# A change to a kernel

A Trainium2 kernel in raw Bass for eight cores. Each change is traced through the code before it is run; then its result is given, and at the end why.

## The inputs

From the reference program:

~~~python
kernel_name = 'mk_conv_seq_d2_conv_nchw64_r2_8c1685'
~~~

The reference program's inputs, by name, type and shape, before any split over the cores:

~~~text
x: float32 [32, 32, 32, 32]
L0_conv_pe_g: float32 [32]
L0_conv_pe_b: float32 [32]
L0_conv_norm1_g: float32 [2, 32]
L0_conv_norm1_b: float32 [2, 32]
L0_conv_qkv_w: float32 [2, 32, 96]
L0_conv_qkv_b: float32 [2, 96]
L0_conv_proj_w: float32 [2, 32, 32]
L0_conv_proj_b: float32 [2, 32]
L0_conv_rpb: float32 [2, 225, 8]
L0_conv_norm2_g: float32 [2, 32]
L0_conv_norm2_b: float32 [2, 32]
L0_conv_fc1_w: float32 [2, 32, 64]
L0_conv_fc1_b: float32 [2, 64]
L0_conv_fc2_w: float32 [2, 64, 32]
L0_conv_fc2_b: float32 [2, 32]
L1_conv_Wg: float32 [16, 32]
L1_conv_bg: float32 [16]
L1_conv_Wz: float32 [32, 16]
L1_conv_bz: float32 [32]
~~~

## The kernel

This version passes the check below. Parts that the changes do not touch are left out, as marked.

~~~python
from contextlib import ExitStack
import numpy as np
import concourse.bass as bass
from concourse import mybir
F32 = mybir.dt.float32
F32R = mybir.dt.float32r
ACT = mybir.ActivationFunctionType
ALU = mybir.AluOpType
AX_X = mybir.AxisListType.X
P = 128
CORES = 8
C, SIDE = 32, 32
QUAD = P // C
IMGS = QUAD
TOK = SIDE * SIDE
WS, SHIFT, NH = 8, 4, 8
HD = C // NH
WTOK = WS * WS
SCALE = HD ** -0.5
HID = 2 * C
CI = C // 2
EPS = 1e-5
HALF = 512
HALVES = TOK // HALF
UNITS0 = (SIDE // WS) * (SIDE // (2 * WS))
GCOL = 32
EXP_AND_LN, GELU = 6, 10
def shape_constants():
    p = np.arange(P)
    f = np.float32
# ... lines 31 to 44 stand in the diff
    cols["head8"] = ((p[:, None] % C) // HD == np.arange(NH)[None]).astype(f)
    x = p % 32
# ... lines 47 to 54 left out
    for r in range(P):
        j, half, t, h = r // 64, r // 32 % 2, r % 32 // NH, r % NH
# ... lines 57 to 88 left out
    at, spans = 0, {}
# ... lines 90 to 100 left out
    cols = {"pe_g": images(w["pe_g"]), "pe_b": images(w["pe_b"])}
    for b in range(2):
        for name, key, at in (("n1g", "norm1_g", 0), ("n1b", "norm1_b", 0), ("n2g", "norm2_g", 0), ("n2b", "norm2_b", 0),
                              ("qb", "qkv_b", 0), ("kb", "qkv_b", C), ("vb", "qkv_b", 2 * C), ("pb", "proj_b", 0),
                              ("f2b", "fc2_b", 0), ("f1b0_", "fc1_b", 0), ("f1b1_", "fc1_b", C)):
# ... lines 106 to 120 left out
    table = w["rpb"].transpose(0, 2, 1)
# ... lines 122 to 125 left out
def build(nc, x, consts, spans, weights, places, biases, out):
    ctx = ExitStack()
    with ctx:
        def sb(name, shape, dt=F32, where=ctx):
            return where.enter_context(nc.sbuf_tensor(name, shape, dt))
        def sem(name):
            return ctx.enter_context(nc.semaphore(name))
        ps = ctx.enter_context(nc.psum_tensor("ps", [P, 8, HALF], F32))
        xa = sb("xa", [P, TOK])
        xb = sb("xb", [P, TOK])
        cst = sb("cst", [P, consts.shape[1]])
        def const(name):
            return cst[:, spans[name][0]:spans[name][1]]
        ident, centre = const("ident"), const("centre")
# ... lines 140 to 142 left out
        def v(name):
            return wts[:, places[name][0]:places[name][1]]
        byq = sb("byq", [P, 2, NH * WTOK])
# ... lines 146 to 159 stand in the diff
        wg1 = sb("wg1", [P, GCOL])
        wghi = sb("wghi", [P, GCOL], F32R)
# ... lines 162 to 175 left out
        nd2 = sb("nd2", [P, 2, 2 * P])
        rcp = sb("rcp", [P, 2, P])
# ... lines 178 to 185 stand in the diff
        qx = sb("qx", [P, 2, 2, NH, WTOK])
# ... lines 187 to 191 left out
        hn = sb("hn", [P, TOK])
# ... lines 193 to 204 left out
        s_const = sem("s_const")
        s_x = [sem(f"s_x{h}") for h in range(HALVES)]
        s_wts, s_rest, s_bm, s_biask = (
            sem("s_wts"), sem("s_rest"), sem("s_bm"), [sem(f"s_biask{b}") for b in range(2)])
        p_set, p_mask, s_onehot, s_ind, s_gw, s_bq0, s_bk0 = [sem(n) for n in (
# ... lines 210 to 219 stand in the diff
        (n_hi, n_lo, n_mx, n_red, n_m8, n_mt, n_cr, n_g, n_gv, n_s, n_exp, n_pv, n_y, n_z, n_nd, n_rcp, n_tmp,
         n_res, n_zero) = [sem("n_" + n) for n in (
             "hi lo mx red m8 mt cr g gv s exp pv y z nd rcp tmp res zero".split())]
        n_ops = [sem(f"n_ops{i}") for i in range(QUAD)]
        n_c = [sem(f"n_c{u}") for u in range(HALVES * IMGS)]
        n_first = [sem(f"n_first{n}") for n in range(2)]
        n_xq = [sem(f"n_xq{u}") for u in range(HALVES * IMGS)]
        n_out = [sem(f"n_out{n}") for n in range(2)]
        def after(eng, signal, count):
            if count > 0:
                eng.wait_ge(signal, count)
# ... lines 231 to 329 stand in the diff
                return [(0, WS, WS * it)]
            if it < SIDE // WS - 1:
                return [(0, WS, WS * it + SHIFT)]
            return [(0, SHIFT, SIDE - SHIFT), (SHIFT, SHIFT, 0)]
# ... lines 334 to 346 stand in the diff
                return None
            it, k = divmod(u % UNITS0, 2)
# ... lines 349 to 355 left out
        def att_tensor(pe, u0, n, mlp, ahead, src):
            blk = u0 // n
            end = u0 + n
            def values(u, b, keyed):
                pe.wait_ge(a_hs, u + 1)
                pe.wait_ge(a_k32, keyed)
                after(pe, a_vx, u)
                nc.tensor.matmul(ps[:, 0, P:2 * P], hs[:, u % 3, :], wv[:, blk].rearrange("p i c -> p (i c)"),
                                 start=True, stop=True).then_inc(a_v, 1)
# ... lines 365 to 371 stand in the diff
                                 start=True, stop=True).then_inc(a_qk, 1)
            def max_scores(u, b, at):
# ... lines 374 to 421 left out
            def project(u, b, valued):
                pe.wait_ge(a_ots, u + 1)
                pe.wait_ge(a_vx, valued)
                if not last_of_block(u):
                    after(pe, a_res, u)
                for w in range(2):
                    for i in range(IMGS):
# ... lines 429 to 469 stand in the diff
                    max_scores(u + 1, 1 - b, 2)
                if u > u0:
                    denominators(u - 1, 1 - b)
# ... lines 473 to 489 stand in the diff
            end = u0 + n
            def queries(u, b):
# ... lines 492 to 494 left out
                nc.scalar.activation(q32[:, b], pq, ACT.Identity, bias=fold(blk, 0)).then_inc(a_q32, 1)
# ... lines 496 to 501 left out
            def max_queries(u, b):
                act.wait_ge(a_q32, u + 1)
                after(act, a_mx, 4 * u - 4)
                for a in range(2):
                    for j in range(2):
                        r = slice(64 * a + C * j, 64 * a + C * j + C)
                        op = nc.scalar.activation(pairs(qm, b, a)[r, :, j], q32[r, b], ACT.Copy)
                op.then_inc(a_qm, 1)
# ... lines 510 to 513 left out
            def values(u, b):
                act.wait_ge(a_v, u + 1)
                after(act, a_pv, u - 1)
                for w in range(2):
                    r = slice(64 * w, 64 * w + 64)
                    for e in range(2):
                        at = 8 * e + HD * w
                        op = nc.scalar.activation(
                            vx[r, b].rearrange("p i (g e) c -> p i g e c", e=2)[:, :, :, e, at:at + HD],
                            pvv[r, :, :, e], ACT.Copy)
                op.then_inc(a_vx, 1)
            def sums_copy(u, b):
                act.wait_ge(a_pv, u + 1)
                after(act, a_ots, u - 1)
                nc.scalar.activation(nd[:, b].rearrange("p i n -> p (i n)"), po, ACT.Copy).then_inc(a_nd, 1)
            def invert_sums(u, b):
                act.wait_ge(a_den, u + 1)
                after(act, a_rden, u)
                nc.scalar.activation(lden[:], pdn, ACT.Ln).then_inc(a_ld, 1)
                act.wait_ge(a_ld, u + 1)
                after(act, a_ots, u - 1)
                nc.scalar.activation(rden[:, b].rearrange("p i n -> p (i n)"), lden[:], ACT.Exp, scale=-1.0)\
# ... lines 536 to 554 stand in the diff
                    queries(u + 2, b)
                    keys(u + 2, b)
                if u > u0:
                    invert_sums(u - 1, 1 - b)
                if u + 1 < end:
# ... lines 560 to 573 stand in the diff
            end = u0 + n
            def spread(u, b):
                dve.wait_ge(a_q32, u + 1)
                after(dve, a_s, 4 * u - 4)
                nc.vector.tensor_tensor(
                    qx[:, b], q32[:, b].unsqueeze(2).broadcast_to([P, 2, NH, WTOK]),
                    head8.unsqueeze(1).unsqueeze(3).broadcast_to([P, 2, NH, WTOK]), ALU.mult).then_inc(a_qx, 1)
# ... lines 581 to 593 left out
            def max_spread(u, b):
# ... lines 595 to 598 left out
                nc.vector.tensor_tensor(mxx[:, b].rearrange("p h (s n) -> p (h s) n", s=2),
                                        mrow[:, b].unsqueeze(1).broadcast_to([P, 2 * NH, 32]),
                                        const("hsel").unsqueeze(2).broadcast_to([P, 2 * NH, 32]),
                                        ALU.mult).then_inc(a_mxx, 1)
            def residual(u):
                it, b = divmod(u - u0, 2)
                dve.wait_ge(a_pr, u + 1)
                for w in range(2):
                    window = ppr(u)[:, w, :].rearrange("p (r s) -> p r s", s=WS)
                    for r, count, y in strip(blk, it):
                        at = rows[:, y:y + count, 16 * b + 8 * w:16 * b + 8 * w + 8]
                        op = nc.vector.scalar_tensor_tensor(at, window[:, r:r + count], fold(blk, 3), at,
                                                            ALU.add, ALU.add)
# ... lines 612 to 646 stand in the diff
            blk = u0 // n
            def stage(u, it, keyed):
                pool.wait_ge(s_norm[half_of(blk, u)], norm + 1)
# ... lines 650 to 700 left out
        def pool_settle(pool, op):
            pool_steps[0] += 1
# ... lines 703 to 709 stand in the diff
            return mm
        def fold_tensor(blk):
            nc.tensor.matmul(pfold(blk)[:, 16:16 + C], const("sel")[0:C, :], v(f"rp{blk}")[0:C, :], start=True, stop=True)
            for c in range(3):
                fold_product(blk, c, v(f"rq{blk}")[0:C, c * C:(c + 1) * C], v(f"n1b{blk}")[0:C])
            for f in range(2):
# ... lines 716 to 725 stand in the diff
            for c, name in ((1, "kb"), (2, "vb"), (4, "f1b0_"), (5, "f1b1_")):
# ... lines 727 to 748 stand in the diff
                for e in range(2):
# ... lines 750 to 753 left out
        def attention_onehots(dve):
# ... lines 755 to 757 left out
            for a in range(2):
                other = slice(64 - 64 * a, 128 - 64 * a)
# ... lines 760 to 763 left out
        def bias_masked(kind):
            to, plain = bmq[:, kind], byq[:, 1].rearrange("p (h m) -> p h m", h=NH)
# ... lines 766 to 769 left out
        def bias_high(act):
            act.wait_ge(s_byk, 64)
            nc.scalar.activation(bst[:], byk[:], ACT.Copy).then_inc(s_byhi, 1)
        def bias_low(dve):
            dve.wait_ge(s_byhi, 1)
# ... lines 775 to 786 stand in the diff
                to = kbx[other].rearrange("p b (w a) h m -> p b a w (h m)", a=2)[:, b, a, ws]
                biases_of = bmq[other, kind].rearrange("p h m -> p (h m)").unsqueeze(1)\
                    .broadcast_to([64, ws.stop - ws.start, NH * WTOK])
                sp.dma_start(to.bitcast(F32), biases_of.bitcast(F32)).then_inc(s_biask[b], 16)
# ... lines 791 to 798 left out
        def split(dve, h):
# ... lines 800 to 818 left out
        py = ps[:, 6, :]
# ... lines 820 to 837 left out
        def nl_tensor(pe):
            def max_scores(m):
                i, s = divmod(m, 2 * BLOCKS)
                if s == 0:
                    pe.wait_ge(n_ops[i], OPERANDS)
                if m in (AHEAD, BLOCKS):
                    for signal in n_first:
                        pe.wait_ge(signal, 1 + m // BLOCKS)
# ... lines 846 to 853 stand in the diff
                after(pe, n_cr, u)
# ... lines 855 to 857 left out
            def values(i):
                pe.wait_ge(n_cr, 2 * i + 1)
                for m in range(BLOCKS):
                    mm = nc.tensor.matmul(pg[:, m, :], lop[:, i, m * P:(m + 1) * P], gw[:], start=True, stop=True)
                mm.then_inc(n_g, 1)
# ... lines 863 to 878 left out
            def finish(u):
# ... lines 880 to 884 left out
                for o, w in ((pnum, v("wz")), (pden, const("den"))):
                    for q in range(QUAD):
                        mm = nc.tensor.matmul(o[C * q:C * q + C, :], w, ys[:, u % 2, q * P:(q + 1) * P],
                                              start=True, stop=True)
                mm.then_inc(n_z, 1)
            def rest():
                for step in range(STEPS):
                    e = step - LEAD
                    if AHEAD <= step < SCORES:
                        max_scores(step)
                    if AHEAD <= step < LEAD:
                        keep_clock(6, 1)
                    if 0 <= e < SCORES:
                        exp_scores(e)
                    if (q := one_of(e - SUMS_LAG - QUEUED + 1, QUEUED, 2 * PARTS)) is not None:
                        sums(q // 2, q % 2)
                    if (u := one_of(step - ROWS_AT, BLOCKS, PARTS)) is not None:
# ... lines 902 to 907 left out
        def add_tokens(engine, u):
            t = tmp[:, u % 2, :].rearrange("p (y x) -> p y x", x=SIDE)
            own = xq[:, u, :].rearrange("p (y x) -> p y x", x=SIDE)
            for x0, x1 in ((0, SIDE - SHIFT), (SIDE - SHIFT, SIDE)):
                tx = (x0 + SHIFT) % SIDE
# ... lines 913 to 928 left out
            def invert_sums(u, part):
                at = part * P // 2
                if part == 0:
                    dve.wait_ge(n_nd, u + 1)
                    after(dve, n_tmp, u - 1)
                nc.vector.reciprocal(rcp[:, u % 2, at:at + P // 2], nd2[:, u % 2, P + at:P + at + P // 2])\
                    .then_inc(n_rcp, 1)
# ... lines 936 to 1052 left out
        def _(sp):
            sp.dma_start(cst[:, 0:FIRST_CONSTS], consts[:, 0:FIRST_CONSTS]).then_inc(s_const, 16)
            sp.dma_start(wts[:], weights).then_inc(s_wts, 16)
            sp.dma_start(cst[:, FIRST_CONSTS:], consts[:, FIRST_CONSTS:]).then_inc(s_rest, 16)
            for n in range(2):
                for r in range(2):
# ... lines 1059 to 1064 stand in the diff
            bias_rows(sp, 0, slice(0, 2), PLAIN)
            bias_rows(sp, 1, slice(0, 1), PLAIN)
            bias_rows(sp, 1, slice(1, 2), RIGHT)
            sp.wait_ge(a_mx, 4 * (TOTAL - 3))
            bias_rows(sp, 0, slice(0, 2), BELOW)
            sp.wait_ge(a_mx, 4 * (TOTAL - 2))
# ... lines 1071 to 1073 left out
            for n in range(2):
                sp.wait_ge(n_out[n], 16 * QUAD * PARTS // 2)
        @block.gpsimd
        def _(pool):
# ... lines 1078 to 1086 stand in the diff
                pool.wait_ge(a_kb, 2 * min(u + 3, UNITS0))
# ... lines 1088 to 1093 stand in the diff
            pool.wait_ge(s_gw, 1)
            def rows_beside(u):
                tile, i = ((lop, 1.0), (rop, 0.0))[u % 2], u // 2
                if i < IMGS:
                    pool.wait_ge(a_kb, 2 * min(UNITS0 + u + 3, 2 * UNITS0))
                    pool.wait_ge(a_hs, min(UNITS0 + u + 4, 2 * UNITS0))
                    pool.wait_ge(a_ots, UNITS0 + max(u - 1, 0))
                    nc.gpsimd.memset(tile[0][3 * C:P, i].bitcast(F32), tile[1]).then_inc(n_zero, 1)
                    pool.wait_ge(n_zero, u + 1)
            att_pool(pool, UNITS0, UNITS0, xa, 3, rows_beside)
            nl_pool(pool)
# ... lines 1105 to 1172 stand in the diff
            max_scores_ahead, rest = nl_tensor(pe)
            for m in range(AHEAD - 1):
                max_scores_ahead(m)
            contract(pe, 1, 1)
            max_scores_ahead(AHEAD - 1)
            keep_clock(7, 10)
            rest()
        @block.scalar
        def _(act):
            x_q = x.rearrange("i c h w -> (i c) (h w)")
            for h in range(HALVES):
                act.dma_start(half_cols(xa, h), x_q[:, h * HALF:(h + 1) * HALF]).then_inc(s_x[h], 16)
            for r in range(2):
# ... lines 1186 to 1230 stand in the diff
            table(EXP_AND_LN)
            for h in range(HALVES):
                act.wait_ge(s_mres[h], 2)
            nl_scalar(act)
        @block.vector
        def _(dve):
# ... lines 1237 to 1264 stand in the diff
            mlp_residual(dve, 1, 1)
# ... lines 1266 to 1288 left out
~~~

## The check

Each version is built for the chip and then run in the instruction-level simulator with its race detector on. The run must end, and the outputs must be finite and agree with the reference within bounds. A version can fail by a data race, a semaphore race, a deadlock, NaN or inf, wrong values, a read of memory that it has not written, or a refusal by the build. The simulator fills memory that was never written with NaN and refuses most reads of bytes that still belong to an earlier tile. The race detector takes semaphore waits and drains, with what follows from them, as order. Queue order serves between TensorE's matmuls and transposes, except in the row-tile case below; on another engine it does not order a compute instruction's write after an earlier compute instruction's read, whatever the distance. It also counts as data races, when nothing orders them, two engines on one PSUM bank and 32-partition quadrant, reads included; two matmuls from different row tiles of one tiling mode into one bank and quadrant; and two Pool instructions in which different Q7 cores both read or both write the same 16 partitions, the cores being counted from each operand's start partition. A wait on an engine's compute instruction covers its earlier compute instructions. Most reads of SBUF or PSUM bytes last written under another tensor's name are refused, padding included.

## Change 1, to the kernel above

~~~diff
--- before.py
+++ after.py
@@ -31,14 +31,7 @@
     cols = {}
     same = (p[:, None] // C == p[None, :] // C).astype(f)
     cols["centre"] = np.eye(P, dtype=f) - same / f(C)
-    varsel = np.zeros((P, C), f)
-    varsel[p, p // C] = f(1) / f(C)
-    cols["varsel"] = varsel
-    spread = np.zeros((P, QUAD, QUAD, C), f)
-    for t in range(QUAD):
-        for i in range(QUAD):
-            spread[C * t + i, t, i] = 1
-    cols["spread"] = spread.reshape(P, QUAD * P)
+    cols["share"] = np.full((P, C), f(1) / f(C))
     cols["eps"] = np.full((P, 1), EPS, f)
     cols["onehot"] = np.tile(np.eye(WTOK, dtype=f), (2, 2))
     cols["img4"] = (p[:, None] // C == np.arange(QUAD)[None]).astype(f)
@@ -146,14 +139,13 @@
         byk = sb("byk", [P, 2, NH * WTOK])
         bmq = sb("bmq", [P, 4, NH, WTOK], F32R)
         bst = sb("bst", [P, 2, NH * WTOK], F32R)
-        sc1 = sb("sc1", [P, 2, 3 * C])
-        sc2 = sb("sc2", [P, 2, HID])
+        byr = sb("byr", [P, NH * WTOK], F32R)
+        gained = sb("gained", [P, 2, 3 * C + HID])
+        level = sb("level", [P, 2, 3 * C + HID])
         wq = sb("wq", [P, 2, QUAD, C])
         wk = sb("wk", [P, 2, QUAD, C])
         wv = sb("wv", [P, 2, QUAD, C])
         wp = sb("wp", [P, 2, 2, C])
-        w1 = sb("w1", [P, 2, 2, QUAD, C])
-        w2 = sb("w2", [P, 2, 2, QUAD, C])
         folds = sb("folds", [P, 2, 6])
         def fold(blk, c):
             return folds[:, blk, c:c + 1]
@@ -178,8 +170,8 @@
         tmp = sb("tmp", [P, 2, P])
         res = sb("res", [P, 2, P // SIDE, SIDE])
         sq = sb("sq", [P, HALVES, HALF])
-        sd = sb("sd", [P, HALVES, P])
-        rs = sb("rs", [P, HALVES, P])
+        lnv = sb("lnv", [P, HALVES, HALF])
+        rs = sb("rs", [P, HALVES, HALF])
         ge = sb("ge", [P, 2, 2, HALF])
         qm = sb("qm", [P, 2, 4, 2, WTOK], F32R)
         kbx = sb("kbx", [P, 2, 4, NH, WTOK], F32R)
@@ -210,10 +202,10 @@
             "p_set", "p_mask", "s_onehot", "s_ind", "s_gw", "s_bq0", "s_bk0")]
         s_byk, s_byhi, s_bst = sem("s_byk"), sem("s_byhi"), sem("s_bst")
         s_foldmm, s_fold, s_set = sem("s_foldmm"), sem("s_fold"), sem("s_set")
-        s_wset = sem("s_wset")
-        (s_cen, s_kept, s_sq, s_var, s_sd, s_rstd, s_bc, s_norm, s_aff, s_f1, s_gelu, s_f2, s_mres) = [
+        s_wset, s_gain, s_lvl, s_level, s_byr = [sem(n) for n in "s_wset s_gain s_lvl s_level s_byr".split()]
+        (s_cen, s_al, s_sq, s_var, s_ln, s_rstd, s_norm, s_aff, s_f1, s_gelu, s_half, s_f2, s_mres) = [
             [sem(f"s_{n}{h}") for h in range(HALVES)]
-            for n in "cen kept sq var sd rstd bc norm aff f1 gelu f2 mres".split()]
+            for n in "cen al sq var ln rstd norm aff f1 gelu half f2 mres".split()]
         (a_hs, a_qk, a_v, a_q32, a_k32, a_qm, a_kb, a_qx, a_vx, a_mx, a_red, a_mt, a_mxx, a_s, a_exp,
          a_pv, a_nd, a_den, a_ld, a_rden, a_ots, a_pr, a_res, a_kbd) = [sem("a_" + n) for n in (
              "hs qk v q32 k32 qm kb qx vx mx red mt mxx s exp pv nd den ld rden ots pr res kbd".split())]
@@ -231,99 +223,117 @@
         def units(n, body):
             for i in range(n):
                 body(i // 2, i % 2, lambda off: 0 <= i + off < n)
-        varsel = const("varsel")
-        spread = const("spread").rearrange("p (t n) -> p t n", t=QUAD)
+        share = const("share")
         def half_cols(t, h):
             return t[:, h * HALF:(h + 1) * HALF]
         def turned(h):
             first = h * HALF + SHIFT * SIDE
             count = min(HALF, TOK - first)
             return [(first, count, 0)] + [(0, HALF - count, count)] * (count < HALF)
-        def token_half(n, h):
-            return turned(h) if n == 4 else [(h * HALF, HALF, 0)]
-        def norm_banks(n, h):
-            if h == 0 and n in (2, 4):
-                return 2, 2, 2
-            if (n, h) == (3, 0):
-                return 1, 7, 4
-            if (n, h) == (3, 1):
-                return 6, 6, 6
-            return 2 * h, 2 * h + 1, 4 + h
-        def pcen(n, h):
-            return ps[:, norm_banks(n, h)[0], :]
-        def pvar(n, h):
-            return ps[:, norm_banks(n, h)[1], 0:P]
-        def pbc(n, h):
-            return ps[:, norm_banks(n, h)[2], :]
+        centres = ps[:, 4:8, 0:P]
+        spreads = ps[:, 4:8, P:2 * P]
+        def quarter(n, h, j):
+            return (h * HALF + j * P + (SHIFT * SIDE if n == 4 else 0)) % TOK
         def centred(pe, n, h, src):
-            for first, count, to in token_half(n, h):
-                mm = nc.tensor.matmul(pcen(n, h)[:, to:to + count], centre, src[:, first:first + count], start=True, stop=True)
+            for j in range(QUAD):
+                at = quarter(n, h, j)
+                for i in range(QUAD):
+                    r = slice(C * i, C * i + C)
+                    mm = nc.tensor.matmul(centres[C * j:C * j + C, i], centre[r, r], src[r, at:at + P], start=True, stop=True)
             mm.then_inc(s_cen[h], 1)
         def variances(pe, n, h):
             pe.wait_ge(s_sq[h], n + 1)
-            for t in range(QUAD):
-                mm = nc.tensor.matmul(pvar(n, h)[C * t:C * t + C], varsel, sq[:, h, t * P:(t + 1) * P],
-                                      start=True, stop=True)
+            for i in range(QUAD):
+                for j in range(QUAD):
+                    r = slice(C * j, C * j + C)
+                    mm = nc.tensor.matmul(spreads[C * i:C * i + C, j], share[r], sq[r, h, i * P:(i + 1) * P],
+                                          start=True, stop=True)
             mm.then_inc(s_var[h], 1)
-        def factors(pe, n, h):
-            pe.wait_ge(s_rstd[h], n + 1)
-            for t in range(QUAD):
-                mm = nc.tensor.matmul(pbc(n, h)[:, t * P:(t + 1) * P], spread[:, t], rs[:, h], start=True, stop=True)
-            mm.then_inc(s_bc[h], 1)
+        def aligned(h):
+            return ps[:, 2 + h, :]
+        def centred_aligned(pe, h):
+            nc.tensor.matmul(aligned(h), centre, half_cols(xa, h), start=True, stop=True).then_inc(s_al[h], 1)
         def keep_clock(bank, n):
             for _ in range(n):
                 nc.tensor.matmul(ps[:, bank, 0:P], centre, centre, start=True, stop=True)
         def squares(act, n, h):
             act.wait_ge(s_cen[h], n + 1)
-            nc.scalar.activation(sq[:, h], pcen(n, h), ACT.Square).then_inc(s_sq[h], 1)
+            nc.scalar.activation(sq[:, h].rearrange("p (i t) -> p i t", i=QUAD), centres, ACT.Square).then_inc(s_sq[h], 1)
         def deviations(act, n, h):
             act.wait_ge(s_var[h], n + 1)
-            nc.scalar.activation(sd[:, h], pvar(n, h), ACT.Ln, bias=const("eps")).then_inc(s_sd[h], 1)
-            act.wait_ge(s_sd[h], n + 1)
-            nc.scalar.activation(rs[:, h], sd[:, h], ACT.Exp, scale=-0.5).then_inc(s_rstd[h], 1)
-        def kept(act, n, h, dst):
-            act.wait_ge(s_cen[h], n + 1)
-            nc.scalar.activation(half_cols(dst, h), pcen(n, h), ACT.Copy).then_inc(s_kept[h], 1)
-        def normalised(dve, n, h, dst):
-            dve.wait_ge(s_bc[h], n + 1)
-            dve.wait_ge(s_kept[h], n + 1)
-            nc.vector.tensor_tensor(half_cols(dst, h), half_cols(dst, h), pbc(n, h), ALU.mult).then_inc(s_norm[h], 1)
+            nc.scalar.activation(lnv[:, h].rearrange("p (j t) -> p j t", j=QUAD), spreads, ACT.Ln,
+                                 bias=const("eps")).then_inc(s_ln[h], 1)
+            act.wait_ge(s_ln[h], n + 1)
+            after(act, s_norm[h], n)
+            nc.scalar.activation(rs[:, h], lnv[:, h], ACT.Exp, scale=-0.5).then_inc(s_rstd[h], 1)
+        def normalised(dve, n, h, src, dst):
+            dve.wait_ge(s_rstd[h], n + 1)
+            at = quarter(n, h, 0)
+            count = min(HALF, TOK - at)
+            for first, to, size in ((at, 0, count), (0, count, HALF - count)):
+                if size:
+                    o = slice(h * HALF + to, h * HALF + to + size)
+                    op = nc.vector.tensor_tensor(dst[:, o], src[:, first:first + size], rs[:, h, to:to + size], ALU.mult)
+            op.then_inc(s_norm[h], 1)
         def embedded(dve, h):
+            dve.wait_ge(s_al[h], 1)
+            dve.wait_ge(s_rstd[h], 1)
+            nc.vector.scalar_tensor_tensor(half_cols(xa, h), aligned(h), v("pe_g"), rs[:, h], ALU.mult, ALU.mult)\
+                .then_inc(s_norm[h], 1)
             dve.wait_ge(s_norm[h], 1)
-            nc.vector.tensor_scalar(half_cols(xa, h), half_cols(xa, h), v("pe_g"), v("pe_b"),
-                                    ALU.mult, ALU.add).then_inc(s_aff[h], 1)
+            nc.vector.tensor_scalar(half_cols(xa, h), half_cols(xa, h), v("pe_b"), None, ALU.add).then_inc(s_aff[h], 1)
         def table(number):
             nc.scalar.add_instruction(mybir.InstLoadActFuncSet(name=nc.get_next_instruction_name(), act_func_set_id=number))
         def hidden(h, f):
-            return ps[:, 2 + f if h else 3 - f, :]
+            return ps[:, (2, 4)[h] + f, :]
+        def folded(h):
+            return ps[:, (2, 6)[h]:(4, 8)[h], 0:HALF // 2]
         def expand(pe, blk, h):
             pe.wait_ge(s_norm[h], 2 * blk + 3)
-            for f in range(2):
-                nc.tensor.matmul(hidden(h, f), w1[:, blk, f].rearrange("p a b -> p (a b)"),
-                                 half_cols(hn, h), start=True, stop=True).then_inc(s_f1[h], 1)
+            for i in range(QUAD):
+                for f in range(2):
+                    r, o = slice(C * i, C * i + C), C * ((i + f) % QUAD)
+                    at = 3 * C + C * f
+                    mm = nc.tensor.matmul(hidden(h, f)[o:o + C], level[r, blk, at:at + C], half_cols(hn, h)[r],
+                                          start=True, stop=True)
+            mm.then_inc(s_f1[h], 1)
         def gelu(act, blk, h, f):
-            act.wait_ge(s_f1[h], 2 * blk + f + 1)
+            act.wait_ge(s_f1[h], blk + 1)
             nc.scalar.activation(ge[:, h, f, :], hidden(h, f), ACT.Gelu,
                                  bias=fold(blk, 4 + f)).then_inc(s_gelu[h], 1)
         def contract(pe, blk, h):
             pe.wait_ge(s_gelu[h], 2 * blk + 2)
-            for f in range(2):
-                mm = nc.tensor.matmul(ps[:, 4 + h, :], w2[:, blk, f].rearrange("p a b -> p (a b)"), ge[:, h, f, :],
-                                      start=(f == 0), stop=(f == 1))
+            for first in range(2):
+                for i in range(QUAD):
+                    for part in range(2):
+                        f = (first + part) % 2
+                        g = C * ((i + f) % QUAD)
+                        mm = nc.tensor.matmul(folded(h)[C * i:C * i + C, part], v(f"r2{blk}")[g:g + C, C * f:C * f + C],
+                                              ge[g:g + C, h, f, part * (HALF // 2):(part + 1) * (HALF // 2)],
+                                              start=(first == 0), stop=(first == 1))
+                if first == 0:
+                    mm.then_inc(s_half[h], 1)
+                    pe.wait_ge(s_half[h], blk + 1)
             mm.then_inc(s_f2[h], 1)
         def mlp_residual(dve, blk, h):
             dve.wait_ge(s_f2[h], blk + 1)
-            bank = ps[:, 4 + h, :]
             if blk == 1:
-                for first, count, to in turned(h):
-                    own = xb[:, first:first + count]
-                    op = nc.vector.scalar_tensor_tensor(own, bank[:, to:to + count], v("f2b1"), own, ALU.add, ALU.add)
+                for part in range(2):
+                    at = (h * HALF + part * (HALF // 2) + SHIFT * SIDE) % TOK
+                    pieces = [(at, 0, min(HALF // 2, TOK - at))]
+                    if at + HALF // 2 > TOK:
+                        pieces.append((0, TOK - at, at + HALF // 2 - TOK))
+                    for first, to, size in pieces:
+                        own = xb[:, first:first + size]
+                        op = nc.vector.scalar_tensor_tensor(own, folded(h)[:, part, to:to + size], v("f2b1"), own, ALU.add, ALU.add)
                 op.then_inc(s_mres[h], 1)
                 return
-            bank, from_rows, to_rows = [t.rearrange("p (y x) -> p y x", x=SIDE) for t in (bank, half_cols(xa, h), half_cols(xb, h))]
-            for x0, x1, tx in ((SHIFT, SIDE, 0), (0, SHIFT, SIDE - SHIFT)):
-                op = nc.vector.scalar_tensor_tensor(to_rows[:, :, tx:tx + x1 - x0], bank[:, :, x0:x1], v("f2b0"),
-                                                    from_rows[:, :, x0:x1], ALU.add, ALU.add)
+            for part in range(2):
+                o = slice(h * HALF + part * (HALF // 2), h * HALF + (part + 1) * (HALF // 2))
+                bank, from_rows, to_rows = [t.rearrange("p (y x) -> p y x", x=SIDE) for t in (folded(h)[:, part], xa[:, o], xb[:, o])]
+                for x0, x1, tx in ((SHIFT, SIDE, 0), (0, SHIFT, SIDE - SHIFT)):
+                    op = nc.vector.scalar_tensor_tensor(to_rows[:, :, tx:tx + x1 - x0], bank[:, :, x0:x1], v("f2b0"),
+                                                        from_rows[:, :, x0:x1], ALU.add, ALU.add)
             op.then_inc(s_mres[h], 1)
         def strip(blk, it):
             if blk == 0:
@@ -334,13 +344,13 @@
         pq = ps[:, 0, 0:P].rearrange("p (w n) -> p w n", w=2)
         pvv = ps[:, 0, P:2 * P].rearrange("p (i g e d) -> p i g e d", i=IMGS, e=2, d=HD)
         pk = ps[:, 0, 2 * P:3 * P].rearrange("p (w n) -> p w n", w=2)
-        EXP_BANKS = (1, 4, 5, 7)
+        EXP_BANKS = (4, 5, 6, 7)
         TILES = (0, 2, 1, 3)
         def last_of_block(u):
             return u % UNITS0 == UNITS0 - 1
-        po, pdn = ps[:, 6, 0:256], ps[:, 6, 256:512]
+        po, pdn = ps[:, 1, 0:256], ps[:, 1, 256:512]
         def ppr(u):
-            bank, at = (6, 0) if last_of_block(u) else (0, 3 * P)
+            bank, at = (1, 0) if last_of_block(u) else (0, 3 * P)
             return ps[:, bank, at:at + P].rearrange("p (w n) -> p w n", w=2)
         def masked_kind(u):
             if u < UNITS0:
@@ -365,7 +375,7 @@
             def queries_keys(u, b):
                 pe.wait_ge(a_hs, u + 1)
                 after(pe, a_k32, u)
-                after(pe, a_vx, min(u - 1, end) if u > u0 + 1 else u)
+                after(pe, a_vx, u - 1 if u > u0 + 1 else u)
                 after(pe, a_res, u - 4)
                 nc.tensor.matmul(ps[:, 0, 0:P], wq[:, blk].rearrange("p i c -> p (i c)"), hs[:, u % 3, :], start=True, stop=True)
                 nc.tensor.matmul(ps[:, 0, 2 * P:3 * P], wk[:, blk].rearrange("p i c -> p (i c)"), hs[:, u % 3, :],
@@ -429,41 +439,29 @@
                         mm = nc.tensor.matmul(ppr(u)[C * i:C * i + C, w, :], wp[:, blk, w, :], ots[:, b, i, :],
                                               start=True, stop=True)
                 mm.then_inc(a_pr, 1)
-            values(u0, 0, u0)
             queries_keys(u0, 0)
+            values(u0, 0, u0 + 1)
             ahead(0)
-            pe.wait_ge(a_vx, u0 + 1)
             queries_keys(u0 + 1, 1)
             if blk == 0:
-                keep_clock(7, 4)
-            for at in range(2):
-                if blk == 1:
-                    pe.wait_ge(s_gelu[1], at + 1)
+                keep_clock(1, 6)
+                pe.wait_ge(s_bk0, 64)
+            for at in range(4):
                 max_scores(u0, 0, at)
-            ahead(1)
-            max_scores(u0, 0, 2)
-            max_scores(u0, 0, 3)
-            if blk == 0:
-                keep_clock(7, 4)
+                if at == 1:
+                    ahead(1)
             ahead(2)
-            ahead(3)
-            if blk == 1:
-                pe.wait_ge(s_mres[1], 1)
             for u in range(u0, end):
                 b = u % 2
                 if u == end - 1:
-                    pe.wait_ge(a_red, 4 * end)
-                    pe.wait_ge(a_res, u0 + n // 2)
-                    centred(pe, mlp, 0, src)
+                    pe.wait_ge(s_ln[0], mlp + 1)
                 exp_scores(u, b)
-                if u == u0:
-                    ahead(4)
                 if u + 1 < end:
                     max_scores(u + 1, 1 - b, 0)
                     max_scores(u + 1, 1 - b, 1)
                 else:
-                    pe.wait_ge(s_kept[0], mlp + 1)
-                    variances(pe, mlp, 0)
+                    pe.wait_ge(a_red, 4 * end)
+                    expand(pe, blk, 0)
                 if u + 2 < end:
                     queries_keys(u + 2, b)
                 if u + 1 < end:
@@ -473,17 +471,22 @@
                 if u + 1 < end:
                     values(u + 1, 1 - b, min(u + 3, end))
                     max_scores(u + 1, 1 - b, 3)
+                if u == end - 2:
+                    pe.wait_ge(a_exp, 4 * u + 4)
+                    pe.wait_ge(a_res, u0 + n // 2)
+                    centred(pe, mlp, 0, src)
                 sums(u, b)
+                if u == end - 2:
+                    variances(pe, mlp, 0)
                 if u - 2 >= u0:
                     project(u - 2, b, min(u + 2, end))
             denominators(end - 1, 1)
-            factors(pe, mlp, 0)
-            expand(pe, blk, 0)
-            pe.wait_ge(a_res, end - 2)
             project(end - 2, 0, end)
-            keep_clock(5, 5)
             contract(pe, blk, 0)
-            keep_clock(5, 6)
+            if blk == 0:
+                pe.wait_ge(s_mres[0], 1)
+                centred(pe, 3, 0, xb)
+                variances(pe, 3, 0)
             project(end - 1, 1, end)
         def att_scalar(act, u0, n, mlp, ahead):
             blk = u0 // n
@@ -536,19 +539,15 @@
                     .then_inc(a_rden, 1)
             queries(u0, 0)
             keys(u0, 0)
+            max_queries(u0, 0)
             values(u0, 0)
-            max_queries(u0, 0)
             ahead(0)
             queries(u0 + 1, 1)
             keys(u0 + 1, 1)
             max_queries(u0 + 1, 1)
             ahead(1)
-            ahead(2)
             for u in range(u0, end):
                 b = u % 2
-                if u == end - 1:
-                    squares(act, mlp, 0)
-                    kept(act, mlp, 0, hn)
                 for i in range(IMGS):
                     exps(u, b, i)
                 if u + 2 < end:
@@ -560,14 +559,16 @@
                     values(u + 1, 1 - b)
                 if u + 2 < end:
                     max_queries(u + 2, b)
-                if u == end - 1:
+                if u == end - 2:
+                    squares(act, mlp, 0)
+                sums_copy(u, b)
+                if u == end - 2:
                     deviations(act, mlp, 0)
-                sums_copy(u, b)
-            invert_sums(end - 1, 1)
             table(GELU)
             for f in range(2):
                 gelu(act, blk, 0, f)
             table(EXP_AND_LN)
+            invert_sums(end - 1, 1)
         def att_vector(dve, u0, n, tokens, mlp, ahead):
             rows = tokens[:].rearrange("p (y x) -> p y x", x=SIDE)
             blk = u0 // n
@@ -612,35 +613,30 @@
                 op.then_inc(a_res, 1)
             ahead(0)
             first_keys(u0)
-            if blk == 0:
-                spread(u0, 0)
+            spread(u0, 0)
             for at in range(4):
                 maxima(u0, 0, at)
-                if at == 1:
-                    ahead(1)
+            ahead(1)
             max_spread(u0, 0)
-            if blk == 1:
-                spread(u0, 0)
             ahead(2)
             for u in range(u0, end):
                 b = u % 2
+                if u == end - 1:
+                    normalised(dve, mlp, 0, tokens, hn)
                 if u - 3 >= u0:
                     residual(u - 3)
-                if u == u0:
-                    ahead(3)
                 if u + 1 < end:
                     spread(u + 1, 1 - b)
                     for at in range(4):
                         maxima(u + 1, 1 - b, at)
                     max_spread(u + 1, 1 - b)
             residual(end - 3)
-            normalised(dve, mlp, 0, hn)
+            residual(end - 2)
+            mlp_residual(dve, blk, 0)
             dve.wait_ge(a_rden, end)
             dve.wait_ge(a_nd, end)
             dve.wait_ge(a_ots, end - 1)
             nc.vector.tensor_tensor(ots[:, 1], nd[:, 1], rden[:, 1], ALU.mult).then_inc(a_ots, 1)
-            residual(end - 2)
-            mlp_residual(dve, blk, 0)
             residual(end - 1)
         def att_pool(pool, u0, n, normed, norm, between):
             rows = normed[:].rearrange("p (y x) -> p y x", x=SIDE)
@@ -703,7 +699,7 @@
             op.then_inc(p_set, 1)
             pool.wait_ge(p_set, pool_steps[0])
         def pfold(blk):
-            return ps[:, 6 + blk, 0:64]
+            return ps[:, 0, 64 * blk:64 * blk + 64]
         def fold_product(blk, to, w, vector):
             for i in range(QUAD):
                 mm = nc.tensor.matmul(pfold(blk)[C * i:C * i + C, to:to + 1], w, vector, start=True, stop=True)
@@ -716,10 +712,10 @@
                 mm = fold_product(blk, 4 + f, v(f"r1{blk}")[0:C, f * C:(f + 1) * C], v(f"n2b{blk}")[0:C])
             mm.then_inc(s_foldmm, 1)
         def fold_values(pe, blk):
-            pe.wait_ge(s_fold, blk + 1)
+            pe.wait_ge(s_fold, 2)
             fold_product(blk, 8, v(f"rp{blk}")[0:C, :], folds[0:C, blk, 2:3]).then_inc(s_foldmm, 1)
         def fold_vector(dve, blk):
-            dve.wait_ge(s_foldmm, blk + 1)
+            dve.wait_ge(s_foldmm, 2)
             for j in range(2):
                 nc.vector.tensor_scalar(wp[:, blk, j, :], pfold(blk)[:, 16:16 + C], const("jsel")[:, j:j + 1], None, ALU.mult)
             nc.vector.tensor_scalar(fold(blk, 0), pfold(blk)[:, 0:1], v(f"qb{blk}"), SCALE, ALU.add, ALU.mult)
@@ -727,22 +723,31 @@
                 op = nc.vector.tensor_scalar(fold(blk, c), pfold(blk)[:, c:c + 1], v(f"{name}{blk}"), None, ALU.add)
             op.then_inc(s_fold, 1)
         def fold_last(dve, blk):
-            dve.wait_ge(s_foldmm, blk + 3)
+            dve.wait_ge(s_foldmm, 4)
             nc.vector.tensor_scalar(fold(blk, 3), pfold(blk)[:, 8:9], v(f"pb{blk}"), None, ALU.add).then_inc(s_fold, 1)
         def weights_pool(pool, blk):
-            nc.gpsimd.tensor_scalar(sc1[:, blk, 0:C], v(f"rq{blk}")[:, 0:C], v(f"n1g{blk}"), SCALE, ALU.mult, ALU.mult)
-            nc.gpsimd.tensor_scalar(sc1[:, blk, C:3 * C], v(f"rq{blk}")[:, C:3 * C], v(f"n1g{blk}"), 0.0, ALU.mult, ALU.add)
-            pool_settle(pool, nc.gpsimd.tensor_scalar(sc2[:, blk], v(f"r1{blk}"), v(f"n2g{blk}"), 0.0, ALU.mult, ALU.add))
             own = img4.unsqueeze(2).broadcast_to([P, QUAD, C])
-            nc.gpsimd.tensor_tensor(wq[:, blk], sc1[:, blk, 0:C].unsqueeze(1).broadcast_to([P, QUAD, C]), own, ALU.mult)
-            nc.gpsimd.tensor_tensor(wk[:, blk], sc1[:, blk, C:2 * C].unsqueeze(1).broadcast_to([P, QUAD, C]), own, ALU.mult)
-            nc.gpsimd.tensor_tensor(wv[:, blk], sc1[:, blk, 2 * C:3 * C].unsqueeze(1).broadcast_to([P, QUAD, C]), own, ALU.mult)
-            for f in range(2):
-                nc.gpsimd.tensor_tensor(w1[:, blk, f], sc2[:, blk, f * C:f * C + C].unsqueeze(1).broadcast_to([P, QUAD, C]),
-                                        own, ALU.mult)
-                op = nc.gpsimd.tensor_tensor(
-                    w2[:, blk, f], v(f"r2{blk}")[:, f * C:f * C + C].unsqueeze(1).broadcast_to([P, QUAD, C]), own, ALU.mult)
+            pool.wait_ge(s_level, blk + 1)
+            for n, w in enumerate((wq, wk, wv)):
+                op = nc.gpsimd.tensor_tensor(w[:, blk], level[:, blk, C * n:C * n + C].unsqueeze(1).broadcast_to([P, QUAD, C]),
+                                             own, ALU.mult)
             op.then_inc(s_wset, 1)
+        def gains(pool, blk):
+            g = gained[:, blk]
+            nc.gpsimd.tensor_scalar(g[:, 0:C], v(f"rq{blk}")[:, 0:C], v(f"n1g{blk}"), SCALE, ALU.mult, ALU.mult)
+            nc.gpsimd.tensor_scalar(g[:, C:3 * C], v(f"rq{blk}")[:, C:3 * C], v(f"n1g{blk}"), 0.0, ALU.mult, ALU.add)
+            nc.gpsimd.tensor_scalar(g[:, 3 * C:], v(f"r1{blk}"), v(f"n2g{blk}"), 0.0, ALU.mult, ALU.add).then_inc(s_gain, 1)
+        def plevel(blk):
+            return ps[:, 1, 256 * blk:256 * blk + 3 * C + HID]
+        def level_tensor(pe):
+            pe.wait_ge(s_gain, 2)
+            for blk in range(2):
+                mm = nc.tensor.matmul(plevel(blk), centre, gained[:, blk], start=True, stop=True)
+            mm.then_inc(s_lvl, 1)
+        def level_copies(act):
+            act.wait_ge(s_lvl, 1)
+            for blk in range(2):
+                nc.scalar.activation(level[:, blk], plevel(blk), ACT.Copy).then_inc(s_level, 1)
         def attention_zeros(pool):
             pool_settle(pool, nc.gpsimd.memset(vx[:].rearrange("p b t h e -> p (b t h e)"), 0.0))
             for j in range(2):
@@ -775,12 +780,15 @@
             nc.vector.tensor_tensor(bst[64:P], byk[64:P], bst[64:P].bitcast(F32), ALU.subtract).then_inc(s_bst, 1)
         def bias_by_query(act):
             act.wait_ge(s_bq0, 32)
+            nc.scalar.activation(byr[:], byq[:, 0], ACT.Copy).then_inc(s_byr, 1)
+        def bias_rows_plain(sp):
+            sp.wait_ge(s_byr, 1)
             for a in range(2):
                 other = slice(64 - 64 * a, 128 - 64 * a)
-                op = nc.scalar.activation(
-                    kbx[other].rearrange("p b (w a) h m -> p (b w) a (h m)", a=2)[:, :, a],
-                    byq[other, 0].unsqueeze(1).broadcast_to([64, 4, NH * WTOK]), ACT.Copy)
-            op.then_inc(s_bk0, 1)
+                for b in range(2):
+                    to = kbx[other].rearrange("p b (w a) h m -> p b a w (h m)", a=2)[:, b, a]
+                    sp.dma_start(to.bitcast(F32), byr[other].unsqueeze(1).broadcast_to([64, 2, NH * WTOK]).bitcast(F32))\
+                        .then_inc(s_bk0, 16)
         def bias_rows(sp, b, ws, kind):
             for a in range(2):
                 other = slice(64 - 64 * a, 128 - 64 * a)
@@ -846,8 +854,6 @@
                 after(pe, n_red, m - 2)
                 scores(ps[:, m % 3, :], lop[0:P - 1], rop[0:P - 1], i, *block_and_half(m)).then_inc(n_mx, 1)
             def max_scores_ahead(m):
-                if m == 2:
-                    pe.wait_ge(s_gelu[1], 4)
                 max_scores(m)
             def max_rows(u):
                 pe.wait_ge(n_m8, u + 1)
@@ -1059,6 +1065,7 @@
                     sp.dma_start(byk[64 * r:64 * r + 64, n], biases[n, 1]).then_inc(s_byk, 16)
             for r in range(2):
                 sp.dma_start(byq[64 * r:64 * r + 64, 1], biases[1, 0]).then_inc(s_bm, 16)
+            bias_rows_plain(sp)
             RIGHT, BELOW, BOTH, PLAIN = range(4)
             sp.wait_ge(p_mask, 4)
             sp.wait_ge(a_mx, 4 * UNITS0)
@@ -1078,9 +1085,10 @@
             pool_settle(pool, attention_zeros(pool))
             pool.wait_ge(s_const, CONST_LOADED)
             pool.wait_ge(s_wts, 16)
+            for blk in range(2):
+                gains(pool, blk)
             pool.wait_ge(s_rest, 16)
             weights_pool(pool, 0)
-            weights_pool(pool, 1)
             def between(u):
                 if u == 0:
                     pool.wait_ge(s_bm, 32)
@@ -1088,6 +1096,9 @@
                 if u < 4:
                     bias_masked(u).then_inc(p_mask, 1)
                     pool.wait_ge(p_mask, u + 1)
+                if u == 4:
+                    weights_pool(pool, 1)
+                    pool.wait_ge(s_wset, 2)
             att_pool(pool, 0, UNITS0, xb, 1, between)
             pool.wait_ge(a_ots, UNITS0)
             value_weights(pool)
@@ -1105,68 +1116,62 @@
         @block.tensor
         def _(pe):
             pe.wait_ge(s_const, CONST_LOADED)
-            keep_clock(5, 4)
-            for h in range(HALVES):
-                pe.wait_ge(s_x[h], 16)
-                centred(pe, 0, h, xa)
-            for h in range(HALVES):
-                variances(pe, 0, h)
-            keep_clock(5, 3)
-            for h in range(HALVES):
-                factors(pe, 0, h)
+            keep_clock(1, 6)
+            pe.wait_ge(s_x[0], 16)
+            centred(pe, 0, 0, xa)
+            centred_aligned(pe, 0)
+            variances(pe, 0, 0)
+            pe.wait_ge(s_x[1], 16)
+            pe.wait_ge(s_ln[0], 1)
+            centred(pe, 0, 1, xa)
+            centred_aligned(pe, 1)
+            variances(pe, 0, 1)
+            level_tensor(pe)
+            pe.wait_ge(s_aff[0], 1)
+            pe.wait_ge(s_ln[1], 1)
+            centred(pe, 1, 0, xa)
+            variances(pe, 1, 0)
             pe.wait_ge(s_rest, 16)
-            pe.wait_ge(s_wts, 16)
             fold_tensor(0)
-            for h in range(HALVES):
-                pe.wait_ge(s_aff[h], 1)
-                centred(pe, 1, h, xa)
             fold_tensor(1)
-            for h in range(HALVES):
-                variances(pe, 1, h)
-            keep_clock(5, 3)
+            pe.wait_ge(s_aff[1], 1)
+            pe.wait_ge(s_ln[0], 2)
+            centred(pe, 1, 1, xa)
+            variances(pe, 1, 1)
             for blk in range(2):
                 fold_values(pe, blk)
-            for h in range(HALVES):
-                factors(pe, 1, h)
+            pe.wait_ge(s_level, 2)
+            keep_clock(1, 3)
             pe.wait_ge(s_wset, 1)
             pe.wait_ge(s_fold, FOLDED)
             pe.wait_ge(s_onehot, 1)
-            pe.wait_ge(s_ind, 1)
-            pe.wait_ge(s_bk0, 1)
-            pe.wait_ge(s_bst, 1)
-            att_tensor(pe, 0, UNITS0, 2, lambda step: None, xa)
-            pe.wait_ge(s_mres[0], 1)
-            centred(pe, 3, 0, xb)
+            def first_scores(step):
+                if step == 2:
+                    pe.wait_ge(s_ind, 1)
+                    pe.wait_ge(s_bst, 1)
+                    pe.wait_ge(s_ln[1], 2)
+            att_tensor(pe, 0, UNITS0, 2, first_scores, xa)
             pe.wait_ge(a_res, UNITS0)
+            pe.wait_ge(s_ln[0], 4)
             centred(pe, 2, 1, xa)
-            variances(pe, 3, 0)
             variances(pe, 2, 1)
-            keep_clock(6, 4)
-            factors(pe, 3, 0)
-            keep_clock(6, 6)
             pe.wait_ge(s_wset, 2)
             def second_half(step):
                 if step == 0:
-                    factors(pe, 2, 1)
-                    keep_clock(7, 4)
+                    pe.wait_ge(s_ln[1], 3)
                     expand(pe, 0, 1)
                 elif step == 1:
                     contract(pe, 0, 1)
-                elif step == 2:
+                else:
                     pe.wait_ge(s_mres[1], 1)
                     centred(pe, 3, 1, xb)
-                elif step == 3:
-                    pe.wait_ge(s_kept[1], 4)
                     variances(pe, 3, 1)
-                else:
-                    factors(pe, 3, 1)
+                    pe.wait_ge(s_ln[1], 4)
             att_tensor(pe, UNITS0, UNITS0, 4, second_half, xb)
             pe.wait_ge(a_res, 2 * UNITS0)
             centred(pe, 4, 1, xb)
             variances(pe, 4, 1)
-            keep_clock(7, 5)
-            factors(pe, 4, 1)
-            keep_clock(7, 3)
+            pe.wait_ge(s_ln[1], 5)
             expand(pe, 1, 1)
             pe.wait_ge(n_zero, 2 * IMGS)
             pe.wait_ge(s_gw, 1)
@@ -1186,45 +1191,39 @@
                 act.dma_start(byq[64 * r:64 * r + 64, 0], biases[0, 0]).then_inc(s_bq0, 16)
             table(EXP_AND_LN)
             act.wait_ge(s_const, CONST_LOADED)
-            for n in range(2):
-                for h in range(HALVES):
-                    squares(act, n, h)
-                for h in range(HALVES):
-                    deviations(act, n, h)
-                for h in range(HALVES):
-                    kept(act, n, h, (xa, xb)[n])
-                if n == 0:
-                    bias_by_query(act)
+            for h in range(HALVES):
+                squares(act, 0, h)
+                deviations(act, 0, h)
+            level_copies(act)
+            bias_by_query(act)
+            squares(act, 1, 0)
+            deviations(act, 1, 0)
+            squares(act, 1, 1)
+            deviations(act, 1, 1)
             act.wait_ge(s_rest, 16)
             nc.scalar.activation(cls[:], const("cls"), ACT.Copy)
             nc.scalar.activation(off[:], const("off").rearrange("p (t n) -> p t n", t=3), ACT.Copy)
             nc.scalar.activation(ind[:], const("ind").rearrange("p (t n) -> p t n", t=4), ACT.Copy).then_inc(s_ind, 1)
             bias_high(act)
             act.wait_ge(s_fold, FOLDED)
-            act.wait_ge(s_wset, 1)
             act.wait_ge(s_onehot, 1)
             att_scalar(act, 0, UNITS0, 2, lambda step: None)
             squares(act, 3, 0)
+            deviations(act, 3, 0)
             squares(act, 2, 1)
-            deviations(act, 3, 0)
-            kept(act, 3, 0, xa)
             deviations(act, 2, 1)
-            kept(act, 2, 1, hn)
-            table(GELU)
             def second_half(step):
                 if step == 0:
+                    table(GELU)
                     for f in range(2):
                         gelu(act, 0, 1, f)
                     table(EXP_AND_LN)
-                elif step == 1:
+                else:
                     squares(act, 3, 1)
-                else:
-                    kept(act, 3, 1, xa)
                     deviations(act, 3, 1)
             att_scalar(act, UNITS0, UNITS0, 4, second_half)
             squares(act, 4, 1)
             deviations(act, 4, 1)
-            kept(act, 4, 1, hn)
             table(GELU)
             for f in range(2):
                 gelu(act, 1, 1, f)
@@ -1237,28 +1236,26 @@
             attention_onehots(dve)
             dve.wait_ge(s_wts, 16)
             for h in range(HALVES):
-                normalised(dve, 0, h, xa)
                 embedded(dve, h)
             dve.wait_ge(s_rest, 16)
+            normalised(dve, 1, 0, xa, xb)
             for blk in range(2):
                 fold_vector(dve, blk)
+            normalised(dve, 1, 1, xa, xb)
             for blk in range(2):
                 fold_last(dve, blk)
-            for h in range(HALVES):
-                normalised(dve, 1, h, xb)
             bias_low(dve)
             att_vector(dve, 0, UNITS0, xa, 2, lambda step: None)
-            normalised(dve, 3, 0, xa)
+            normalised(dve, 3, 0, xb, xa)
+            normalised(dve, 2, 1, xa, hn)
             def second_half(step):
-                if step == 0:
-                    normalised(dve, 2, 1, hn)
-                elif step == 1:
+                if step == 1:
                     mlp_residual(dve, 0, 1)
-                elif step == 3:
-                    normalised(dve, 3, 1, xa)
+                elif step == 2:
+                    normalised(dve, 3, 1, xb, xa)
             att_vector(dve, UNITS0, UNITS0, xb, 4, second_half)
             split(dve, 0)
-            normalised(dve, 4, 1, hn)
+            normalised(dve, 4, 1, xb, hn)
             maxima_ahead, rest = nl_vector(dve)
             for m in range(AHEAD - 1):
                 maxima_ahead(m)
~~~

### Trace

1. Inventory, in diff order.
 - Constants: `varsel` and `spread` go; `share` [128,32] arrives.
 - Buffers: `sc1`, `sc2`, `w1`, `w2`, `sd` go; `byr`, `gained`, `level`, `lnv` arrive; `rs` becomes [P,2,512].
 - Semaphores: `s_gain`, `s_lvl`, `s_level`, `s_byr`, `s_al`, `s_ln`, `s_half` arrive; `s_kept`, `s_sd`, `s_bc` go.
 - Norm: `centres` and `spreads` take banks 4-7, columns 0:128 and 128:256; `aligned(h)` takes bank 2+h.
 - MLP: `hidden` is banks 2,3 (h=0) or 4,5 (h=1); `folded` is banks 2,3 or 6,7, columns 0:256.
 - Attention: `EXP_BANKS` is 4-7; `po`, `pdn` and the last `ppr` move to bank 1; the order on PE, ACT and DVE is rearranged.
 - Folds move to bank 0. Weights pass through `gains`, `level_tensor`, `level_copies`, `weights_pool`.
 - Plain bias rows become four DMAs. `max_scores_ahead` loses its `s_gelu[1]` wait. The engine programs are reordered.

2. Norm layout. `centred` writes `centres[C*j:C*j+C, i]` from rows of image i, so bank 4+i receives row tile i. `variances` writes `spreads[C*i:C*i+C, j]` from rows of quadrant j, so bank 4+j receives row tile j. Does any bank and quadrant get two row tiles here? Bank 4 gets tile 0 in both, bank 7 tile 3 in both. `sq` holds token quarter j on partitions and image i on columns; the output returns image i on partitions and j on columns, which matches `rs[:, h]`. For n=4, h=1, the start is 512+128=640, count 384, then 0..127 at offset 384. The indices are sound.

3. Both halves share `centres`. Can half 1 overwrite half 0 before it is read? `centred(pe, 0, 1, xa)` follows `pe.wait_ge(s_ln[0], 1)`, and Ln comes after Square on ACT. Later calls wait on `s_ln[1]` at 1, `s_ln[0]` at 2 and so on. `lnv` reuse: Ln n waits `s_var`, PE waited `s_sq`, and that Square follows the former Exp. `rs` reuse is held by `after(act, s_norm[h], n)`. Closed.

4. Start-up. `fold_tensor` lost its `s_wts` wait. PE has passed `level_tensor`, whose `s_gain` of 2 comes from Pool after `pool.wait_ge(s_wts, 16)`. `level` is written by ACT under `s_level`, and Pool waits for blk+1. `centre` applied to the gained weights replaces centring of the input, while the folds keep the raw weights. `plevel` is 160 columns at 0 and 256 in bank 1; `keep_clock(1, 3)` follows `s_level` 2. Folds in bank 0 alternate by `s_foldmm` 2, `s_fold` 2, `s_foldmm` 4. `embedded` has one PSUM tensor input, which is legal. These close.

5. Bias rows. `s_bk0` receives 2×2 DMAs of 16, which is 64, and PE waits 64 before `max_scores`. SP waits `s_byr`, set by the ACT Copy that writes `byr`. Later `bias_rows` wait `a_mx` 32, which follows PE's wait. Closed. Whether `max_scores` needs `ind` or `bst`, whose waits moved to step 2, stands in left-out lines.

6. `expand`: hidden bank f, quadrant (i+f)%4, row tile i. With f=1, tile 3 writes quadrant 0, so each quadrant gets one tile. `contract`, first=0: part 0 uses tile i, part 1 uses tile i+1, both into quadrant i; first=1 swaps them. Is the swap a row-tile collision? `pe.wait_ge(s_half[h], blk + 1)` stands between the passes. Closed.

7. End of block 0 (UNITS0=8). At u=6 PE waits `a_exp` 28 and `a_res` 4, then writes banks 4-7. DVE has `residual(3)` at u=6, after `project(3)` at u=5, so no cycle. At u=7 `exp_scores` follows `s_ln[0]` 3. `expand` follows `a_red` 32 and `s_norm[0]` 3, and DVE does `normalised` before its wait for further projections. After the loop: `project(6)`, `contract`, `s_mres[0]`, `centred(3,0)`, `variances`, `project(7)`. ACT does gelu, then `invert_sums(7)`, then `squares(3,0)`; `denominators(7)` was already issued. The order advances.

8. Start of block 1. `expand(0,1)` writes banks 4,5 after `s_ln[1]` 3. `contract(0,1)` writes banks 6,7 after both gelus. Then `pe.wait_ge(s_mres[1], 1)` precedes `centred(3,1)`, so DVE's reads of banks 6,7 end first. ACT's step 1 supplies the squares, after `queries(u0+1)`, already issued by PE. Closed.

9. Tail. `expand(1,1)` writes banks 4,5, so the early score tiles in banks 0-2 (`m % 3`) no longer meet `hidden(1, f)`; the removed gelu wait is harmless. Bank 2 was read by `mlp_residual(1,0)`, before `residual(15)` on DVE, and PE waited `a_res` 16.

10. The PE lines that follow are unchanged: `contract(pe, 1, 1)`, `max_scores_ahead(AHEAD - 1)`, `keep_clock(7, 10)`, `rest()`. `keep_clock` writes `ps[:, 7, 0:P]` on all four quadrants. The output of `contract(pe, 1, 1)` is now `folded(1)`, banks 6 and 7, columns 0:256; before it was bank 5. Does anything hold the clock matmuls until DVE has read bank 7? DVE runs `mlp_residual(dve, 1, 1)` after `maxima_ahead(0..AHEAD-2)`, waits only `s_f2[1]` 2, and reads `folded(h)[:, part, ...]`, where part 1 is bank 7.

11. Can `max_scores_ahead(AHEAD - 1)` supply that order? It waits `after(pe, n_red, m - 2)`, a count of AHEAD-3. DVE issues AHEAD-1 maxima before `mlp_residual`, so that count is reached earlier. The `n_first` wait applies to m in (AHEAD, BLOCKS), first met in `rest()` after `keep_clock`. `n_ops[i]` is waited only at s == 0 and precedes this point. No wait on `s_mres[1]` 2 stands between `contract` and `keep_clock`.

12. Consequence: ten matmuls with `start=True` overwrite columns 0:128 of bank 7, with centre times centre, while DVE is free to read them. The Trainium skill, "PSUM — Partial Sum Buffer", says that a TensorE write and a VectorE read in one bank and quadrant at once collide, and that a semaphore must separate them. PE queue order does not reach DVE. The read and write also share bytes, so wrong sums may follow as well.

13. Weighing: layouts, counts and block hand-overs close. The unordered pair, `keep_clock(7, 10)` against `mlp_residual(dve, 1, 1)` on bank 7, exists on every schedule. The forecast is that the race detector will report it before any comparison of values.

Verdict before the run: it fails with a data race (chance of passing: 4 in 100).

### Result

The version failed with a data race.

~~~text
PsumBankConflict: PSUM bank conflict (core 0): DVE READ(ps) and the earlier PE WRITE(ps) both use PSUM bank 7, partitions 0-31, and nothing orders them: the earlier instruction is PE instruction #1542 and engine DVE is only synchronized with PE instructions through #1532.
Prior Instruction I-2604 :  PE Matmult out=[dt.float32@ps_set+3584:[[4096, 128], [1, 128]]] in=[dt.float32@cst_set:[[1793, 128], [1, 128]], dt.float32@cst_set:[[1793, 128], [1, 128]]] start_tensor_calc=True stop_tensor_calc=True tile_size=(128, 128) tile_position=(0, 0) 
Current Instruction I-4523 : DVE TensorScalarPtr out=[dt.float32@xb_set+896:[[1024, 128], [1, 128]]] in=[dt.float32@ps_set+3584:[[4096, 128], [1, 128]], dt.float32@wts_set+277:[[600, 128], [1, 1]], dt.float32@xb_set+896:[[1024, 128], [1, 128]]] op0=AluOpType.add reverse0=False op1=AluOpType.add reverse1=False apply_transpose=False is_tensor_scalar_addr=False is_scalar_tensor_tensor=True is_tensor_tensor_scan=False negate_second_output=False 
~~~

## Trying a fix

Steps 10 to 12 found this: the PE write, instruction #1542, is a `keep_clock(7, 10)` matmul; the DVE read is part 1 of `mlp_residual(dve, 1, 1)`, writing `xb` from column 896. DVE knows PE only through #1532. PE needs a wait on `s_mres[1]` at 2, which also guards bank 6 for `keep_clock(6, 1)`.

~~~diff
--- before.py
+++ after.py
@@ -1181,4 +1181,5 @@
             contract(pe, 1, 1)
             max_scores_ahead(AHEAD - 1)
+            pe.wait_ge(s_mres[1], 2)
             keep_clock(7, 10)
             rest()
~~~

The second increment of `s_mres[1]` comes after DVE's last read of banks 6 and 7, so every later PE write there is ordered. DVE needs only `contract(pe, 1, 1)` and score tiles 0 to `AHEAD - 2`, all issued before the wait, so no cycle arises. The remaining risk is a second fault in the left-out non-local part, which the first run did not reach; it looks small, since the bank's other users there are unchanged. Chance of passing: 85 in 100.

The patched version passed the check.

The run confirms that the wait on `s_mres[1]` at 2 closes the pair on bank 7 without a deadlock; the patched version was not run on a chip. It cures the fault, and gives up the overlap of the ten clock matmuls with DVE's residual. Whether `keep_clock(6, 1)` needed the same guard was not tested alone. The forecast's phrase on DVE's last read of banks 6 and 7 is too wide: the second increment of `s_mres[1]` covers DVE's reads of `folded(1)`, while bank 7 is named again as `pnum` and `pden`, and the order of its uses stands in left-out lines. What the forecast says of DVE's needs and the bank's other users rests partly on left-out lines too.

## Why change 1 failed

A PE write and a DVE read in one bank and quadrant need a semaphore order between them, by the Trainium skill's PSUM page. Before the change the bank kept the two apart: the result lay in bank 5, and the clock matmuls wrote bank 7. A chip can be harmed where the two overlap: a collision raises an error and corrupts reads, and the bytes are shared here as well.

The trace in hindsight. Steps 10 to 12 decided it, and they hold. The trace did not mention the sibling `keep_clock(6, 1)` in `rest()`, which targets the other half of `folded(1)`; whether it raced alone is not shown, since the producers of `n_first` are left out. Step 5 left the moved `s_ind` and `s_bst` waits to left-out lines; the patched version keeps them moved, so the checker accepts them. The same pass settles the closures of steps 2 to 9 for the simulator only.

To carry over. When a result moves to other PSUM banks, list every unchanged instruction that touches those banks, clock-keeping matmuls that name a bank by a literal included. For each pair on two different engines in one bank and quadrant, reads as well as writes, find the semaphore order between them.
